# A change to a kernel

A Trainium2 kernel in raw Bass for eight cores. Each change is traced through the code before it is run; then its result is given, and at the end why.

## The inputs

From the reference program:

~~~python
kernel_name = 'mk_seq_postln_d1_jaxref_1024_58aef8'
def setup_inputs(seed: int = 0):
    np.random.seed(seed)
    _w = jnp.asarray
    def _L0_attn_setup():
        import jax, jax.numpy as jnp
        import numpy as np
        B, S, D, H = (2, 2048, 1024, 16)
        HD = D // H
        def _rope_cos_sin(seq_len, head_dim, base=10000.0):
            i = jnp.arange(head_dim // 2, dtype=jnp.float32)
            theta = base ** (-2.0 * i / head_dim)
            m = jnp.arange(seq_len, dtype=jnp.float32)
            ang = jnp.outer(m, theta)
            return (jnp.cos(ang), jnp.sin(ang))
        def _apply_rope(x, cos, sin):
            xr = x[..., 0::2]
            xi = x[..., 1::2]
            c = cos[None, :, None, :]
            s = sin[None, :, None, :]
            out_r = xr * c - xi * s
            out_i = xr * s + xi * c
            return jnp.stack([out_r, out_i], axis=-1).reshape(x.shape)
        key = jax.random.key(seed)
        ks = jax.random.split(key, 7)
        sc = 1.0 / np.sqrt(D)
        return {'x': jax.random.normal(ks[0], (B, S, D), dtype=jnp.float32), 'wq_w': jax.random.normal(ks[1], (D, D), dtype=jnp.float32) * sc, 'wq_b': jax.random.normal(ks[2], (D,), dtype=jnp.float32) * 0.01, 'wk_w': jax.random.normal(ks[3], (D, D), dtype=jnp.float32) * sc, 'wk_b': jax.random.normal(ks[4], (D,), dtype=jnp.float32) * 0.01, 'wv_w': jax.random.normal(ks[5], (D, D), dtype=jnp.float32) * sc, 'wv_b': jax.random.normal(ks[6], (D,), dtype=jnp.float32) * 0.01}
    _L0_attn_in = _L0_attn_setup()
    def _L0_ffn_setup():
        import jax, jax.numpy as jnp
        import numpy as np
        FP8_MAX = 448.0
        SCALE = 1.0
        _FP8_DTYPE = getattr(jnp, 'float8_e4m3fn', jnp.float16)
        def quantize_e4m3(t, scale):
            return jnp.clip(t / scale, -FP8_MAX, FP8_MAX).astype(_FP8_DTYPE)
        key = jax.random.key(seed)
        kx, kw = jax.random.split(key)
        B, N, C, F = (8, 4096, 1024, 1024)
        x = jax.random.normal(kx, (B, N, C), dtype=jnp.float32)
        weight = jax.random.normal(kw, (F, C), dtype=jnp.float32) * 0.02
        bias = jnp.zeros((F,), dtype=jnp.float32)
        return {'x': x, 'weight': weight, 'bias': bias}
    _L0_ffn_in = _L0_ffn_setup()
    _d = {
        "L0_attn_x": _L0_attn_in["x"],
        "L0_attn_wq_w": _L0_attn_in["wq_w"],
        "L0_attn_wq_b": _L0_attn_in["wq_b"],
        "L0_attn_wk_w": _L0_attn_in["wk_w"],
        "L0_attn_wk_b": _L0_attn_in["wk_b"],
        "L0_attn_wv_w": _L0_attn_in["wv_w"],
        "L0_attn_wv_b": _L0_attn_in["wv_b"],
        "L0_ffn_weight": _L0_ffn_in["weight"],
        "L0_ffn_bias": _L0_ffn_in["bias"],
    }
    _x0 = _d["L0_attn_x"]
    _d["L0_attn_x"] = jax.random.normal(jax.random.fold_in(jax.random.key(seed), 1), (8, 2048, 1024), dtype=_x0.dtype)
    del _x0
    return _d
~~~

## The kernel

This version passes the check below.

~~~python
import numpy as np
import ml_dtypes
import concourse.bass as bass
import concourse.mybir as mybir
from concourse.bass_utils import run_bass_kernel_spmd
from contextlib import ExitStack
F32 = mybir.dt.float32
BF16 = mybir.dt.bfloat16
F8 = mybir.dt.float8e4
AF = mybir.ActivationFunctionType
ALU = mybir.AluOpType
B, S, D, H, HD = 8, 2048, 1024, 16, 64
NT = S // 128
NC = D // 128
NP = H // 2
SHIFT = -8.0
EPS = 1e-5
SWAP = [k ^ 1 for k in range(32)]
NB = 32
NSTEP = NB * NT
SPLIT = 30
def block_of(b):
    return b // 8, (b % 8) // 2, b % 2
JOBS = []
JIDX = {}
FILL = {}
JEND = {}
MMS = {"K": 8, "Q": 8, "V": 16, "T": 4, "F": 8}
def place(job, n0, n1):
    j = len(JOBS)
    JOBS.append(job)
    JIDX[job] = j
    total = MMS[job[0]]
    lo = 0
    for n in range(n0, n1):
        hi = total * (n - n0 + 1) // (n1 - n0)
        if hi > lo:
            FILL.setdefault(n, []).append((j, lo, hi))
            lo = hi
    JEND[j] = n1 - 1
def place_run(jobs, n0, n1):
    ticks = 8 * len(jobs)
    t = 0
    for n in range(n0, n1):
        end = ticks * (n - n0 + 1) // (n1 - n0)
        while t < end:
            job, lo = jobs[t // 8], t % 8
            hi = min(8, lo + end - t)
            w = MMS[job[0]] // 8
            if lo == 0:
                JIDX[job] = len(JOBS)
                JOBS.append(job)
            j = JIDX[job]
            FILL.setdefault(n, []).append((j, lo * w, hi * w))
            t += hi - lo
            if hi == 8:
                JEND[j] = n
for _n, _jobs in ((-1, [("K", 0, 0), ("Q", 0, 0)]), (0, [("V", 0, 0), ("V", 0, 1)]), (1, [("K", 1, 0)]),
                  (2, [("Q", 1, 0), ("K", 0, 1)]), (3, [("V", 0, 2), ("V", 0, 3)]), (4, [("K", 1, 1)]),
                  (5, [("Q", 0, 1)]), (6, [("K", 0, 2)]), (7, [("V", 0, 4), ("V", 0, 5)]), (8, [("K", 1, 2)]),
                  (9, [("Q", 1, 1)]), (10, [("K", 0, 3)]), (11, [("V", 0, 6), ("V", 0, 7)]), (12, [("K", 1, 3)])):
    for _job in _jobs:
        place(_job, _n, _n + 1)
FIRST = len(JOBS)
_run = [("Q", _p, _c) for _c in (2, 3) for _p in (0, 1)]
for _g in range(1, 4):
    _run += [("K", 2 * _g, _c) for _c in range(4)] + [("Q", 2 * _g, 0)] + [("V", _g, _i) for _i in range(8)]
    _run += [("K", 2 * _g + 1, _c) for _c in range(4)] + [("Q", 2 * _g + 1, 0)]
    _run += [("Q", _p, _c) for _c in range(1, 4) for _p in (2 * _g, 2 * _g + 1)]
place_run(_run, 13, 428)
LAST_QKV = len(JOBS) - 1
GROUPS = []
BN1, Y1, BN2, OUT, RS1, RS2 = {}, {}, {}, {}, {}, {}
def at(table, n, what):
    table.setdefault(n, []).append(what)
def layernorm1(tiles, bn, rs, y):
    GROUPS.append(tuple(tiles))
    at(RS1, rs, len(GROUPS) - 1)
    for k, t in enumerate(tiles):
        at(BN1, bn + k, t)
        at(Y1, y + k, t)
def transpose(t, n):
    place(("T", t, 0), n, n + 1)
    place(("T", t, 1), n, n + 1)
def second(t, bn, rs, out):
    at(BN2, bn, t)
    at(RS2, rs, t)
    at(OUT, out, t)
for _t, _n in ((0, 418), (2, 424), (4, 450), (6, 456), (8, 481), (10, 484), (12, 498)):
    layernorm1((_t, _t + 1), _n, _n + 3, _n + 4)
transpose(0, 432)
transpose(1, 434)
_n = 436
for _t in range(6):
    place_run([("F", _t, 0), ("F", _t, 1)], _n, _n + 8)
    _n += 8
    transpose(_t + 2, _n - 1)
place_run([("F", 6, 0), ("F", 6, 1)], 484, 490)
transpose(8, 490)
place_run([("F", 7, 0), ("F", 7, 1)], 490, 495)
transpose(9, 495)
for _t, _n in ((8, 495), (9, 500), (10, 504)):
    place_run([("F", _t, 0), ("F", _t, 1)], _n, _n + (5 if _t == 8 else 4))
    transpose(_t + 2, _n + (5 if _t == 8 else 4))
place_run([("F", 11, 0), ("F", 11, 1)], 508, 512)
transpose(13, 512)
place(("F", 12, 0), 512, 513)
place(("F", 12, 1), 514, 515)
place(("F", 13, 0), 515, 516)
place(("F", 13, 1), 516, 517)
for _t in range(12):
    _n = JEND[JIDX["F", _t, 1]]
    second(_t, _n + 1, _n + 3, _n + 4)
second(12, 517, 518, 519)
second(13, 518, 519, 520)
TAIL = 14
for _t in (14, 15):
    layernorm1((_t,), 514, 515, 516)
    transpose(_t, 518)
for _k, _t in enumerate((14, 15)):
    for _c2 in range(2):
        place(("F", _t, _c2), 519 + _k, 520 + _k)
    second(_t, 521 + _k, 522 + _k, 523 + _k)
NEND = 527
EVAC = {}
for _j in range(len(JOBS)):
    at(EVAC, JEND[_j], _j)
GROUP_OF = {t: gi for gi, ts in enumerate(GROUPS) for t in ts}
def on_act(j):
    kind = JOBS[j][0]
    return (j < FIRST and kind in "KQ") or (kind == "T" and JOBS[j][1] >= TAIL and JOBS[j][2] == 1)
def in_scores(j):
    return JOBS[j][0] == "T" and JOBS[j][1] >= TAIL
BANK, BEFORE = {}, {}
_turn = [j for j in range(len(JOBS)) if not in_scores(j)]
for _k, _j in enumerate(_turn):
    BANK[_j] = _k % 2
    BEFORE[_j] = _turn[_k - 2] if _k >= 2 else None
DVE_EVACS = np.cumsum([0 if on_act(j) else 1 for j in range(len(JOBS))]).tolist()
ACT_EVACS = np.cumsum([1 if on_act(j) else 0 for j in range(len(JOBS))]).tolist()
UNITS = [j for j, job in enumerate(JOBS) if job[0] in "KQ"]
UNIT = {JOBS[j]: u for u, j in enumerate(UNITS)}
PV_AT = {}
for _n in range(NSTEP + 2):
    _b, _kt = _n // NT, _n % NT
    if _b == 0 or _kt < 2 or _kt > 4 or _n >= NSTEP:
        PV_AT[_n] = [_n - 2] if _n >= 2 else []
    else:
        PV_AT[_n] = {2: [], 3: [_n - 3], 4: [_n - 3, _n - 2]}[_kt]
NORM_AT = {16 * (b + 1) + 1: b for b in range(NB)}
NRM_READ, NRM_DONE = [], []
for _b in range(NB):
    _base = NRM_DONE[-1] if _b else 0
    NRM_READ.append(_base + (3 if _b >= SPLIT else 2))
    NRM_DONE.append(NRM_READ[-1] + 1)
NQ = 16
QUANT_AT = {70 + 20 * q: q for q in range(NQ)}
def needs(t):
    return 24 + 2 * (t // 4) + 1 if t < 12 else 30 + (t - 12) // 2
def q_read(g, hp, c):
    return 16 * (8 * g + 2 * c + hp + 1)
def build_nc():
    nc = bass.Bass("TRN2", target_bir_lowering=False)
    def hin(name, shape, dt=F32):
        return nc.dram_tensor(name, list(shape), dt, kind="ExternalInput").ap()
    x_h = hin("x", (4, 128, 4, D))
    xt_h = hin("xTc", (4, 128, NC, 512))
    wq_h = hin("wqg", (NP, 128, NC, 128))
    wk_h = hin("wkg", (NP, 128, NC, 128))
    wv_h = hin("wvg", (4, 128, NC, 256))
    wf_h = hin("wfh", (NQ, 128, 512))
    bq_h = hin("bq", (128, 8))
    bk_h = hin("bk", (128, 8))
    bv_h = hin("bvrep", (128, D))
    bf_h = hin("bfrep", (128, D))
    tab_h = hin("tab", (128, 4, 2, 512), BF16)
    eyb_h = hin("eyebf", (128, 128), BF16)
    out_h = nc.dram_tensor("out", [S, D], F32, kind="ExternalOutput").ap()
    base = 16512
    top = [base]
    def sb(name, shape, dt=F32, offset=None):
        size = int(np.prod(shape[1:])) * {F32: 4, BF16: 2, F8: 1}[dt]
        if offset is None:
            offset = top[0]
            top[0] += (size + 31) // 32 * 32
        return nc.alloc_sbuf_tensor_at(name, list(shape), dt, offset=offset)
    eyebf = sb("eyebf_s", (128, 128), BF16)
    eye8 = sb("eye8", (128, 128), F8)
    bq_s = sb("bq_s", (128, 8))
    bk_s = sb("bk_s", (128, 8))
    rc_s = sb("rc_s", (128, 8))
    bn = sb("bn", (128, 8, 12))
    mv = sb("mv", (128, 8, 2))
    lnv = sb("lnv", (128, 8))
    rstd = sb("rstd", (128, 8))
    nmr = sb("nmr", (128, 8))
    xr = sb("xr", (128, NT, D))
    xT_at = top[0]
    xT = sb("xT", (128, 4, NC, 512), BF16)
    kT = sb("kT", (128, 2, 2, S), BF16)
    qT = sb("qT", (128, 2, S), BF16)
    va = sb("va", (128, 2, NT, 260), BF16)
    tab = sb("tab_s", (128, 4, 2, 512), BF16)
    PT = sb("PT", (128, 4, 1024), BF16)
    wk = sb("wk", (128, 2, NC, 128), BF16)
    wq = sb("wq", (128, 2, NC, 128), BF16)
    wv = sb("wv", (128, NC, 256), BF16)
    wfq = sb("wfq", (128, NC, D), BF16)
    bv_s = sb("bv_s", (128, D))
    wst = sb("wst", (128, 2, 512))
    w16 = sb("w16", (128, 512))
    w8 = sb("w8", (128, 3, 512), F8)
    wd = sb("wd", (128, 512), BF16)
    on_s = sb("on_s", (128, 512))
    raw = sb("raw", (128, 2, 512), BF16)
    t1 = sb("t1", (128, 2, 512), BF16)
    t2 = sb("t2", (128, 2, 512), BF16)
    t3 = sb("t3", (128, 2, 512), BF16)
    assert top[0] <= 229344, top[0]
    bf_s = sb("bf_s", (128, D), offset=xT_at)
    zf = sb("zf", (128, 4, D), offset=xT_at + 4096)
    yq8 = sb("yq8", (128, 2, D), F8, offset=xT_at + 20480)
    yqT = sb("yqT", (128, 2, NC, 128), BF16, offset=xT_at + 22528)
    with ExitStack() as ctx:
        ps_sc = ctx.enter_context(nc.psum_tensor("ps_sc", [128, 2, 1024], F32))
        ps_pv = ctx.enter_context(nc.psum_tensor("ps_pv", [128, 2, 512], F32))
        ps_j = ctx.enter_context(nc.psum_tensor("ps_j", [128, 2, 512], F32))
        def sem(name):
            return ctx.enter_context(nc.semaphore(name))
        ld_bias, ld_eye, ld_bf, ld_wv, ld_bvr = map(sem, ("ld_bias", "ld_eye", "ld_bf", "ld_wv", "ld_bvr"))
        ld_bv0 = sem("ld_bv0")
        ld_tab = [sem("ld_tab%d" % c) for c in range(4)]
        ld_wk = [sem("ld_wk%d" % c) for c in range(2)]
        ld_wq = [sem("ld_wq%d" % c) for c in range(2)]
        ld_x0b = sem("ld_x0b")
        ld_x = [sem("ld_x%d" % c) for c in range(4)]
        ld_xr = [sem("ld_xr%d" % c) for c in range(4)]
        ld_wf = [sem("ld_wf%d" % c) for c in range(2)]
        ones_ok, eye8_ok = map(sem, ("ones_ok", "eye8_ok"))
        job_mm, dve_out, act_out = map(sem, ("job_mm", "dve_out", "act_out"))
        rope = sem("rope")
        sc_done, exp_done, pv_done, nrm = map(sem, ("sc_done", "exp_done", "pv_done", "nrm"))
        wq_dve = sem("wq_dve")
        bn1, rs1, y_ok, yq_pool, yq_dve, ybf = map(sem, ("bn1", "rs1", "y_ok", "yq_pool", "yq_dve", "ybf"))
        bn2, rs2, nm_ok, o_act = map(sem, ("bn2", "rs2", "nm_ok", "o_act"))
        st_out = [sem("st_out%d" % c) for c in range(4)]
        block = ctx.enter_context(nc.Block())
        def bank_of(j):
            if in_scores(j):
                _, t, half = JOBS[j]
                return ps_sc.ap()[:, t - TAIL, half * 512:half * 512 + 512]
            return ps_j.ap()[:, BANK[j], :]
        def evicted(e, j):
            if on_act(j):
                e.wait_ge(act_out, ACT_EVACS[j])
            else:
                e.wait_ge(dve_out, DVE_EVACS[j])
        def bank_free(e, j):
            if in_scores(j):
                e.wait_ge(exp_done, NSTEP)
            elif BEFORE[j] is not None:
                evicted(e, BEFORE[j])
        def yq_ready(e, i):
            if i < TAIL:
                e.wait_ge(yq_pool, i + 1)
            else:
                e.wait_ge(yq_dve, i - TAIL + 1)
        @block.sync
        def _(e):
            e.dma_start(out=bk_s[:], in_=bk_h).then_inc(ld_bias, 16)
            e.dma_start(out=bq_s[:], in_=bq_h).then_inc(ld_bias, 16)
            e.wait_ge(ld_wk[0], 16)
            e.dma_start(out=tab[:, 0], in_=tab_h[:, 0]).then_inc(ld_tab[0], 16)
            e.wait_ge(ld_wq[0], 16)
            e.dma_start(out=bv_s[:, 0:256], in_=bv_h[:, 0:256]).then_inc(ld_bv0, 16)
            e.wait_ge(ld_wq[1], 16)
            e.dma_start(out=tab[:, 1], in_=tab_h[:, 1]).then_inc(ld_tab[1], 16)
            e.wait_ge(ld_x[1], 16)
            e.dma_start(out=tab[:, 2], in_=tab_h[:, 2]).then_inc(ld_tab[2], 16)
            e.wait_ge(ld_x[2], 16)
            e.dma_start(out=tab[:, 3], in_=tab_h[:, 3]).then_inc(ld_tab[3], 16)
            e.wait_ge(ld_x[3], 16)
            e.dma_start(out=bv_s[:, 256:1024], in_=bv_h[:, 256:1024]).then_inc(ld_bvr, 16)
            e.dma_start(out=eyebf[:], in_=eyb_h).then_inc(ld_eye, 16)
            def load_wf(q):
                if q >= 2:
                    e.wait_ge(wq_dve, 6 * (q - 2) + 4)
                e.dma_start(out=wst[:, q % 2, :], in_=wf_h[q]).then_inc(ld_wf[q % 2], 16)
            e.wait_ge(sc_done, 40)
            load_wf(0)
            load_wf(1)
            for q in range(2, NQ):
                load_wf(q)
            e.wait_ge(job_mm, LAST_QKV + 1)
            e.dma_start(out=bf_s[:], in_=bf_h).then_inc(ld_bf, 16)
            for i in range(NT):
                e.wait_ge(o_act, i + 1)
                e.dma_start(out=out_h[i * 128:(i + 1) * 128, :], in_=zf[:, i % 4, :]).then_inc(st_out[i % 4], 16)
            for c in range(4):
                e.wait_ge(st_out[c], 64)
        @block.gpsimd
        def _(e):
            e.dma_start(out=wk[:, 0], in_=wk_h[0]).then_inc(ld_wk[0], 16)
            e.dma_start(out=xT[:, 0, 0:4], in_=xt_h[0, :, 0:4]).then_inc(ld_x[0], 16)
            e.dma_start(out=xT[:, 0, 4:8], in_=xt_h[0, :, 4:8]).then_inc(ld_x0b, 16)
            e.dma_start(out=wq[:, 0], in_=wq_h[0]).then_inc(ld_wq[0], 16)
            e.dma_start(out=wv[:], in_=wv_h[0]).then_inc(ld_wv, 16)
            e.dma_start(out=wk[:, 1], in_=wk_h[1]).then_inc(ld_wk[1], 16)
            e.dma_start(out=wq[:, 1], in_=wq_h[1]).then_inc(ld_wq[1], 16)
            e.memset(va.ap().rearrange("p b t (h d) -> p (b t h) d", d=65)[:, :, 64:65], 1.0).then_inc(ones_ok, 1)
            for c in range(1, 4):
                e.dma_start(out=xT[:, c], in_=xt_h[c]).then_inc(ld_x[c], 16)
            for c in range(4):
                e.dma_start(out=xr[:, 4 * c:4 * c + 4, :], in_=x_h[c]).then_inc(ld_xr[c], 16)
            def load_k(p):
                e.wait_ge(job_mm, JIDX["K", p - 2, 3] + 1)
                e.dma_start(out=wk[:, p % 2], in_=wk_h[p]).then_inc(ld_wk[p % 2], 16)
            def load_q(p):
                e.wait_ge(job_mm, JIDX["Q", p - 2, 3] + 1)
                e.dma_start(out=wq[:, p % 2], in_=wq_h[p]).then_inc(ld_wq[p % 2], 16)
            for g in range(1, 4):
                load_k(2 * g)
                e.wait_ge(job_mm, JIDX["V", g - 1, 7] + 1)
                e.dma_start(out=wv[:], in_=wv_h[g]).then_inc(ld_wv, 16)
                load_k(2 * g + 1)
                load_q(2 * g)
                load_q(2 * g + 1)
            for gi, ts in enumerate(GROUPS):
                for i in ts:
                    e.wait_ge(y_ok, i + 1)
                    if i < TAIL:
                        if i >= 2:
                            e.wait_ge(job_mm, JIDX["T", i - 2, 1] + 1)
                        e.tensor_copy(yq8[:, i % 2, :], xr[:, i, :], saturate=False).then_inc(yq_pool, 1)
                if gi == 0:
                    e.wait_ge(ld_bf, 16)
                for i in ts:
                    if i < TAIL:
                        e.wait_ge(yq_pool, i + 1)
                    e.tensor_add(xr[:, i, :], xr[:, i, :], bf_s[:]).then_inc(ybf, 1)
        @block.tensor
        def _(e):
            e.wait_ge(ones_ok, 1)
            def job_part(j, lo, hi):
                job = JOBS[j]
                kind, total = job[0], MMS[job[0]]
                ps = bank_of(j)
                if lo == 0:
                    bank_free(e, j)
                if kind in "KQ":
                    _, p, c = job
                    w = wk if kind == "K" else wq
                    if lo == 0:
                        e.wait_ge(ld_wk[p % 2] if kind == "K" else ld_wq[p % 2], 16 * (p // 2 + 1))
                        e.wait_ge(ld_x[c], 16)
                    for cc in range(lo, hi):
                        if c == 0 and cc == 4:
                            e.wait_ge(ld_x0b, 16)
                        i = e.matmul(ps, w[:, p % 2, cc, :], xT[:, c, cc, :],
                                     start=(cc == 0), stop=(cc == NC - 1))
                elif kind == "V":
                    _, g, v = job
                    if lo == 0:
                        e.wait_ge(ld_wv, 16 * (g + 1))
                        e.wait_ge(ld_x[v // 2], 16)
                    for m in range(lo, hi):
                        st, cc = 2 * v + m // 8, m % 8
                        i = e.matmul(ps[:, (m // 8) * 256:(m // 8 + 1) * 256],
                                     xT[:, st // 4, cc, (st % 4) * 128:(st % 4 + 1) * 128], wv[:, cc, :],
                                     start=(m == 0), stop=(m == 15), skip_group_check=True)
                elif kind == "T":
                    _, t, half = job
                    if lo == 0:
                        yq_ready(e, t)
                        e.wait_ge(eye8_ok, 1)
                    for m in range(lo, hi):
                        ct = 4 * half + m
                        i = e.matmul(ps[:, m * 128:(m + 1) * 128], yq8[:, t % 2, ct * 128:(ct + 1) * 128],
                                     eye8[:], start=True, stop=True)
                else:
                    _, t, c2 = job
                    if lo == 0:
                        evicted(e, JIDX["T", t, 0])
                        evicted(e, JIDX["T", t, 1])
                        e.wait_ge(wq_dve, 6 * NQ)
                    for cc in range(lo, hi):
                        i = e.matmul(ps, yqT[:, t % 2, cc, :], wfq[:, cc, c2 * 512:(c2 + 1) * 512],
                                     start=(cc == 0), stop=(cc == NC - 1))
                if hi == total:
                    i.then_inc(job_mm, 1)
            def scores(n):
                b, kt = n // NT, n % NT
                g, qc, hp = block_of(b)
                if n >= 2:
                    e.wait_ge(exp_done, n - 1)
                if b < SPLIT:
                    if kt == 0:
                        e.wait_ge(rope, 4 * (UNIT["Q", 2 * g + hp, qc] + 1))
                    if kt % 4 == 0 and qc == 0:
                        e.wait_ge(rope, 4 * (UNIT["K", 2 * g + hp, kt // 4] + 1))
                    for half in range(2):
                        r0 = half * 64
                        i = e.matmul(ps_sc[:, n % 2, half * 512:(half + 1) * 512],
                                     kT[r0:r0 + 64, g % 2, hp, kt * 128:(kt + 1) * 128],
                                     qT[r0:r0 + 64, hp, qc * 512:qc * 512 + 512],
                                     start=True, stop=True, tile_position=(r0, 0))
                else:
                    q0 = 1536 + 256 * (b - SPLIT)
                    if kt == 0:
                        e.wait_ge(rope, 4 * (UNIT["Q", 2 * g, qc] + 1))
                        e.wait_ge(rope, 4 * (UNIT["Q", 2 * g + 1, qc] + 1))
                    for m in range(4):
                        pr, half = m // 2, m % 2
                        r0 = half * 64
                        i = e.matmul(ps_sc[:, n % 2, half * 512 + pr * 256:half * 512 + pr * 256 + 256],
                                     kT[r0:r0 + 64, g % 2, pr, kt * 128:(kt + 1) * 128],
                                     qT[r0:r0 + 64, pr, q0:q0 + 256],
                                     start=True, stop=True, tile_position=(r0, 0))
                i.then_inc(sc_done, 1)
            def pv(n):
                b, kt = n // NT, n % NT
                g, qc, hp = block_of(b)
                e.wait_ge(exp_done, n + 1)
                if kt == 0 and b:
                    e.wait_ge(nrm, NRM_READ[b - 1])
                if kt % 2 == 0 and b % 8 == 0:
                    evicted(e, JIDX["V", g, kt // 2])
                for half in range(2):
                    for t in range(4):
                        h = 2 * (hp if b < SPLIT else t // 2) + half
                        i = e.matmul(ps_pv[:, half, t * 65:t * 65 + 65],
                                     PT[:, n % 4, half * 512 + t * 128:half * 512 + (t + 1) * 128],
                                     va[:, g % 2, kt, h * 65:h * 65 + 65],
                                     start=(kt == 0 and t == 0), stop=(kt == NT - 1 and t == 3),
                                     skip_group_check=True)
                i.then_inc(pv_done, 1)
            for n in range(-1, NEND):
                if 0 <= n < NSTEP:
                    scores(n)
                for j, lo, hi in FILL.get(n, ()):
                    job_part(j, lo, hi)
                for m in PV_AT.get(n, ()):
                    pv(m)
        @block.scalar
        def _(e):
            def rstd_of(mv_sem, mv_count, s0, k, rs_sem, rs_count):
                e.wait_ge(mv_sem, mv_count)
                e.activation(lnv[:, s0:s0 + k], mv[:, s0:s0 + k, 1], AF.Ln, bias=EPS, scale=1.0).then_inc(rs_sem, 1)
                e.wait_ge(rs_sem, rs_count + 1)
                e.activation(rstd[:, s0:s0 + k], lnv[:, s0:s0 + k], AF.Exp, bias=0.0, scale=-0.5).then_inc(rs_sem, 1)
            for n in range(-1, NEND):
                if 0 <= n < NSTEP:
                    e.wait_ge(sc_done, n + 1)
                    if n >= 4:
                        e.wait_ge(pv_done, n - 3)
                    e.activation(PT[:, n % 4, :], ps_sc[:, n % 2, :], AF.Exp,
                                 bias=SHIFT, scale=0.125).then_inc(exp_done, 1)
                for j in EVAC.get(n, ()):
                    if on_act(j):
                        e.wait_ge(job_mm, j + 1)
                        if JOBS[j][0] == "T":
                            _, t, half = JOBS[j]
                            e.wait_ge(job_mm, JIDX["F", t - 2, 1] + 1)
                            e.activation(yqT.ap()[:, t % 2, 4 * half:4 * half + 4, :],
                                         bank_of(j).rearrange("p (c t) -> p c t", t=128),
                                         AF.Copy, bias=0.0, scale=1.0).then_inc(act_out, 1)
                        else:
                            kind, p, c = JOBS[j]
                            u = UNIT[JOBS[j]]
                            if u == 0:
                                e.wait_ge(ld_bias, 32)
                            if u >= 2:
                                e.wait_ge(rope, 4 * (u - 2) + 2)
                            bias_s = bk_s if kind == "K" else bq_s
                            e.activation(raw[:, u % 2, :], bank_of(j), AF.Identity,
                                         bias=bias_s[:, p:p + 1], scale=1.0).then_inc(act_out, 1)
                for gi in RS1.get(n, ()):
                    ts = GROUPS[gi]
                    rstd_of(bn1, 3 * (ts[-1] + 1), ts[0] % 4, len(ts), rs1, 2 * gi)
                for t in RS2.get(n, ()):
                    rstd_of(bn2, 3 * (t + 1), 4 + t % 4, 1, rs2, 2 * t)
                for i in OUT.get(n, ()):
                    s = 4 + i % 4
                    e.wait_ge(nm_ok, i + 1)
                    e.activation(zf[:, i % 4, :], zf[:, i % 4, :], AF.Identity,
                                 bias=nmr[:, s:s + 1], scale=rstd[:, s:s + 1]).then_inc(o_act, 1)
        @block.vector
        def _(e):
            def evac(j):
                job = JOBS[j]
                kind = job[0]
                ps = bank_of(j)
                e.wait_ge(job_mm, j + 1)
                if kind in "KQ":
                    _, p, c = job
                    u = UNIT[job]
                    e.wait_ge(rope, 4 * (u - 2) + 2)
                    bias_s = bk_s if kind == "K" else bq_s
                    e.tensor_scalar_add(raw[:, u % 2, :], ps, bias_s[:, p:p + 1]).then_inc(dve_out, 1)
                elif kind == "V":
                    _, g, v = job
                    if g == 0:
                        e.wait_ge(ld_bv0, 16)
                    else:
                        e.wait_ge(ld_bvr, 16)
                    if g >= 2:
                        e.wait_ge(pv_done, 128 * (g - 1))
                    e.wait_ge(ones_ok, 1)
                    dst = va.ap()[:, g % 2, 2 * v:2 * v + 2, :].rearrange("p t (h d) -> p t h d", d=65)[:, :, :, 0:64]
                    bv = bv_s.ap()[:, g * 256:(g + 1) * 256].rearrange("p (o h d) -> p o h d", o=1, d=64)
                    e.tensor_add(dst, ps.rearrange("p (t h d) -> p t h d", t=2, d=64),
                                 bv.to_broadcast([128, 2, 4, 64])).then_inc(dve_out, 1)
                elif kind == "T":
                    _, t, half = job
                    if t >= 2:
                        e.wait_ge(job_mm, JIDX["F", t - 2, 1] + 1)
                    e.tensor_copy(yqT.ap()[:, t % 2, 4 * half:4 * half + 4, :],
                                  ps.rearrange("p (c t) -> p c t", t=128)).then_inc(dve_out, 1)
                else:
                    _, t, c2 = job
                    e.wait_ge(ybf, t + 1)
                    if t >= 4:
                        e.wait_ge(st_out[t % 4], 16 * (t // 4))
                    e.tensor_add(zf[:, t % 4, c2 * 512:(c2 + 1) * 512], ps,
                                 xr[:, t, c2 * 512:(c2 + 1) * 512]).then_inc(dve_out, 1)
            def rope_unit(u):
                kind, p, c = JOBS[UNITS[u]]
                g = p // 2
                evicted(e, UNITS[u])
                e.wait_ge(ld_tab[c], 16)
                if u >= 2:
                    e.wait_ge(rope, 4 * (u - 1))
                e.tensor_mul(t1[:, u % 2, :], raw[:, u % 2, :], tab[:, c, 0, :]).then_inc(rope, 1)
                e.tensor_mul(t2[:, u % 2, :], raw[:, u % 2, :], tab[:, c, 1, :]).then_inc(rope, 1)
                e.wait_ge(rope, 4 * u + 2)
                e.stream_shuffle(t3.ap()[:, u % 2, :].bitcast(F32), t2.ap()[:, u % 2, :].bitcast(F32),
                                 mask=SWAP).then_inc(rope, 1)
                e.wait_ge(rope, 4 * u + 3)
                if kind == "K":
                    if g >= 2:
                        e.wait_ge(sc_done, 128 * (g - 1))
                    dst = kT[:, g % 2, p % 2, c * 512:(c + 1) * 512]
                else:
                    if g >= 1:
                        e.wait_ge(sc_done, q_read(g - 1, p % 2, c))
                    dst = qT[:, p % 2, c * 512:(c + 1) * 512]
                e.tensor_add(dst, t1[:, u % 2, :],
                             t3[:, u % 2, :]).then_inc(rope, 1)
            def norm(b):
                g, qc, hp = block_of(b)
                k = NRM_DONE[b - 1] if b else 0
                rc = rc_s.ap().rearrange("p (h t one) -> p h t one", h=2, one=1)
                acc = ps_pv.ap()[:, :, 0:260].rearrange("p h (t d) -> p h t d", d=65)
                e.wait_ge(pv_done, (b + 1) * NT)
                if b:
                    e.wait_ge(nrm, k)
                e.reciprocal(rc, acc[:, :, :, 64:65]).then_inc(nrm, 1)
                e.wait_ge(nrm, k + 1)
                if b < SPLIT:
                    on = on_s.ap().rearrange("p (h t d) -> p h t d", h=2, t=4)
                    e.tensor_mul(on, acc[:, :, :, 0:64], rc.to_broadcast([128, 2, 4, 64])).then_inc(nrm, 1)
                    e.wait_ge(nrm, k + 2)
                    e.wait_ge(ld_xr[qc], 16)
                    c0 = (4 * g + 2 * hp) * 64
                    xsl = xr.ap()[:, qc * 4:qc * 4 + 4, c0:c0 + 128].rearrange("p t (h d) -> p h t d", h=2)
                    e.tensor_add(xsl, xsl, on).then_inc(nrm, 1)
                else:
                    on = on_s.ap().rearrange("p (q r h d) -> p h r q d", q=2, r=2, h=2)
                    for h in range(2):
                        e.tensor_mul(on[:, h], acc[:, h, :, 0:64].rearrange("p (r q) d -> p r q d", r=2),
                                     rc[:, h].rearrange("p (r q) one -> p r q one", r=2).to_broadcast(
                                         [128, 2, 2, 64])).then_inc(nrm, 1)
                    e.wait_ge(nrm, k + 3)
                    t0 = 12 + 2 * (b - SPLIT)
                    xsl = xr[:, t0:t0 + 2, g * 256:(g + 1) * 256]
                    e.tensor_add(xsl, xsl, on_s.ap().rearrange("p (q c) -> p q c", q=2)).then_inc(nrm, 1)
            def quant(q):
                w = wst[:, q % 2, :]
                k = 6 * q
                e.wait_ge(ld_wf[q % 2], 16 * (q // 2 + 1))
                if q:
                    e.wait_ge(wq_dve, k)
                e.tensor_scalar(w16[:], w, 0.0625, 28.0, ALU.mult, ALU.min).then_inc(wq_dve, 1)
                e.tensor_scalar(w8[:, 0, :], w, 1.0, -1.0, ALU.min, ALU.max, saturate=False).then_inc(wq_dve, 1)
                e.wait_ge(wq_dve, k + 1)
                e.tensor_scalar(w8[:, 1, :], w16[:], -28.0, 1.0, ALU.max, ALU.mult,
                                saturate=False).then_inc(wq_dve, 1)
                e.tensor_scalar(w8[:, 2, :], w16[:], 0.0625, -0.0625, ALU.min, ALU.max,
                                saturate=False).then_inc(wq_dve, 1)
                e.wait_ge(wq_dve, k + 4)
                e.tensor_sub(wd[:], w8[:, 1, :], w8[:, 2, :]).then_inc(wq_dve, 1)
                e.wait_ge(wq_dve, k + 5)
                e.scalar_tensor_tensor(wfq[:, q // 2, (q % 2) * 512:(q % 2 + 1) * 512], wd[:], 16.0, w8[:, 0, :],
                                       ALU.mult, ALU.add).then_inc(wq_dve, 1)
            def bn_tile(src, slot, done, count):
                e.bn_stats(bn[:, slot, 0:6], src[:, 0:512]).then_inc(done, 1)
                e.bn_stats(bn[:, slot, 6:12], src[:, 512:1024]).then_inc(done, 1)
                e.wait_ge(done, count + 2)
                e.bn_aggr(mv[:, slot, :], bn[:, slot, :]).then_inc(done, 1)
            def first_norm(i):
                s = i % 4
                e.wait_ge(rs1, 2 * (GROUP_OF[i] + 1))
                if i >= TAIL:
                    e.wait_ge(job_mm, JIDX["T", i - 2, 1] + 1)
                    e.tensor_scalar(yq8[:, i % 2, :], xr[:, i, :], mv[:, s, 0:1], rstd[:, s:s + 1],
                                    ALU.subtract, ALU.mult, saturate=False).then_inc(yq_dve, 1)
                    e.wait_ge(yq_dve, i - TAIL + 1)
                e.tensor_scalar(xr[:, i, :], xr[:, i, :], mv[:, s, 0:1], rstd[:, s:s + 1],
                                ALU.subtract, ALU.mult).then_inc(y_ok, 1)
            for n in range(-1, NEND):
                for j in EVAC.get(n, ()):
                    if not on_act(j):
                        evac(j)
                    if j in UNITS and n not in NORM_AT:
                        rope_unit(UNITS.index(j))
                if n in NORM_AT:
                    norm(NORM_AT[n])
                    for j in EVAC.get(n, ()):
                        if j in UNITS:
                            rope_unit(UNITS.index(j))
                if n == 60:
                    e.wait_ge(ld_eye, 16)
                    e.tensor_copy(eye8[:], eyebf[:], saturate=False).then_inc(eye8_ok, 1)
                if n in QUANT_AT:
                    quant(QUANT_AT[n])
                for i in BN1.get(n, ()):
                    e.wait_ge(nrm, NRM_DONE[needs(i)])
                    if i >= 4:
                        e.wait_ge(y_ok, i - 3)
                    bn_tile(xr[:, i, :], i % 4, bn1, 3 * i)
                for i in Y1.get(n, ()):
                    first_norm(i)
                for i in BN2.get(n, ()):
                    evicted(e, JIDX["F", i, 1])
                    if i >= 4:
                        e.wait_ge(o_act, i - 3)
                    bn_tile(zf[:, i % 4, :], 4 + i % 4, bn2, 3 * i)
                for i in OUT.get(n, ()):
                    s = 4 + i % 4
                    e.wait_ge(rs2, 2 * (i + 1))
                    e.scalar_tensor_tensor(nmr[:, s:s + 1], mv[:, s, 0:1], -1.0, rstd[:, s:s + 1],
                                           ALU.mult, ALU.mult).then_inc(nm_ok, 1)
    return nc
def _host_prep(L0_attn_wq_w, L0_attn_wq_b, L0_attn_wk_w, L0_attn_wk_b,
               L0_attn_wv_w, L0_attn_wv_b, L0_ffn_weight, L0_ffn_bias):
    def columns(w, width):
        a = np.asarray(w).T.reshape(NC, 128, D // width, width)
        return np.ascontiguousarray(a.transpose(2, 1, 0, 3))
    wqg = columns(L0_attn_wq_w, 128)
    wkg = columns(L0_attn_wk_w, 128)
    wvg = columns(L0_attn_wv_w, 256)
    wfT = np.asarray(L0_ffn_weight).T.reshape(NC, 128, 2, 512)
    wfh = np.ascontiguousarray(wfT.transpose(0, 2, 1, 3).reshape(NQ, 128, 512))
    bq = np.ascontiguousarray(np.asarray(L0_attn_wq_b).reshape(8, 128).T)
    bk = np.ascontiguousarray(np.asarray(L0_attn_wk_b).reshape(8, 128).T)
    bvrep = np.ascontiguousarray(np.broadcast_to(np.asarray(L0_attn_wv_b)[None, :], (128, D)))
    bfrep = np.ascontiguousarray(np.broadcast_to(np.asarray(L0_ffn_bias)[None, :], (128, D)))
    i = np.arange(HD // 2, dtype=np.float32)
    theta = (np.float32(10000.0) ** (np.float32(-2.0) * i / np.float32(HD))).astype(np.float32)
    m = np.arange(S, dtype=np.float32)
    ang = np.outer(m, theta).astype(np.float32)
    d = np.arange(128) % HD
    cos = np.cos(ang).astype(np.float32).T[d // 2].reshape(128, 4, 512)
    sign = np.where(d % 2 == 0, np.float32(1.0), np.float32(-1.0))[:, None, None]
    sin = sign * np.sin(ang).astype(np.float32).T[d // 2].reshape(128, 4, 512)
    tab = np.ascontiguousarray(np.stack([cos, sin], axis=2).astype(ml_dtypes.bfloat16))
    eyebf = np.eye(128, dtype=ml_dtypes.bfloat16)
    return dict(wqg=wqg, wkg=wkg, wvg=wvg, wfh=wfh, bq=bq, bk=bk, bvrep=bvrep, bfrep=bfrep,
                tab=tab, eyebf=eyebf)
def kernel(L0_attn_x, L0_attn_wq_w, L0_attn_wq_b, L0_attn_wk_w, L0_attn_wk_b,
           L0_attn_wv_w, L0_attn_wv_b, L0_ffn_weight, L0_ffn_bias):
    shared = _host_prep(L0_attn_wq_w, L0_attn_wq_b, L0_attn_wk_w, L0_attn_wk_b,
                        L0_attn_wv_w, L0_attn_wv_b, L0_ffn_weight, L0_ffn_bias)
    x = np.asarray(L0_attn_x, dtype=np.float32)
    nc = build_nc()
    in_maps = []
    for b in range(B):
        m = dict(shared)
        m["x"] = np.ascontiguousarray(x[b].reshape(4, 4, 128, D).transpose(0, 2, 1, 3))
        m["xTc"] = np.ascontiguousarray(x[b].reshape(4, 512, NC, 128).transpose(0, 3, 2, 1))
        in_maps.append(m)
    res = run_bass_kernel_spmd(nc, in_maps, core_ids=list(range(B)))
    out = np.stack([np.asarray(r["out"]) for r in res.results], axis=0)
    return out.astype(np.float32)
~~~

## The check

Each version is built for the chip and then run in the instruction-level simulator with its race detector on. The run must end, and the outputs must be finite and agree with the reference within bounds. A version can fail by a data race, a semaphore race, a deadlock, NaN or inf, wrong values, a read of memory that it has not written, or a refusal by the build. The simulator fills memory that was never written with NaN and refuses most reads of bytes that still belong to an earlier tile. The race detector takes semaphore waits and drains, with what follows from them, as order. Queue order serves between TensorE's matmuls and transposes, except in the row-tile case below; on another engine it does not order a compute instruction's write after an earlier compute instruction's read, whatever the distance. It also counts as data races, when nothing orders them, two engines on one PSUM bank and 32-partition quadrant, reads included; two matmuls from different row tiles of one tiling mode into one bank and quadrant; and two Pool instructions in which different Q7 cores both read or both write the same 16 partitions, the cores being counted from each operand's start partition. A wait on an engine's compute instruction covers its earlier compute instructions. Most reads of SBUF or PSUM bytes last written under another tensor's name are refused, padding included.

## Change 1, to the kernel above

~~~diff
--- before.py
+++ after.py
@@ -18,9 +18,15 @@
 SWAP = [k ^ 1 for k in range(32)]
 NB = 32
 NSTEP = NB * NT
-SPLIT = 30
+SPLIT = 28
 def block_of(b):
-    return b // 8, (b % 8) // 2, b % 2
+    if b < 16:
+        return b // 8, (b % 8) // 2, b % 2
+    if b < SPLIT:
+        return 2 + b % 4 // 2, (b - 16) // 4, b % 2
+    return 2 + b % 2, 3, (b - SPLIT) // 2
+def q_block(p, c):
+    return 8 * (p // 2) + 2 * c + p % 2 if p < 4 else 16 + 4 * c + p - 4
 JOBS = []
 JIDX = {}
 FILL = {}
@@ -63,12 +69,16 @@
         place(_job, _n, _n + 1)
 FIRST = len(JOBS)
 _run = [("Q", _p, _c) for _c in (2, 3) for _p in (0, 1)]
-for _g in range(1, 4):
+for _g in (1, 2):
     _run += [("K", 2 * _g, _c) for _c in range(4)] + [("Q", 2 * _g, 0)] + [("V", _g, _i) for _i in range(8)]
     _run += [("K", 2 * _g + 1, _c) for _c in range(4)] + [("Q", 2 * _g + 1, 0)]
-    _run += [("Q", _p, _c) for _c in range(1, 4) for _p in (2 * _g, 2 * _g + 1)]
-place_run(_run, 13, 428)
-LAST_QKV = len(JOBS) - 1
+    if _g == 1:
+        _run += [("Q", _p, _c) for _c in range(1, 4) for _p in (2, 3)]
+place_run(_run, 13, 256)
+_run = [("K", 6, _c) for _c in range(4)] + [("Q", 6, 0)] + [("V", 3, _i) for _i in range(8)]
+_run += [("K", 7, _c) for _c in range(4)] + [("Q", 7, 0)]
+place_run(_run, 256, 304)
+place_run([("Q", _p, 1) for _p in range(4, 8)], 304, 332)
 GROUPS = []
 BN1, Y1, BN2, OUT, RS1, RS2 = {}, {}, {}, {}, {}, {}
 def at(table, n, what):
@@ -86,33 +96,41 @@
     at(BN2, bn, t)
     at(RS2, rs, t)
     at(OUT, out, t)
-for _t, _n in ((0, 418), (2, 424), (4, 450), (6, 456), (8, 481), (10, 484), (12, 498)):
-    layernorm1((_t, _t + 1), _n, _n + 3, _n + 4)
-transpose(0, 432)
-transpose(1, 434)
-_n = 436
-for _t in range(6):
-    place_run([("F", _t, 0), ("F", _t, 1)], _n, _n + 8)
-    _n += 8
-    transpose(_t + 2, _n - 1)
-place_run([("F", 6, 0), ("F", 6, 1)], 484, 490)
-transpose(8, 490)
-place_run([("F", 7, 0), ("F", 7, 1)], 490, 495)
-transpose(9, 495)
-for _t, _n in ((8, 495), (9, 500), (10, 504)):
-    place_run([("F", _t, 0), ("F", _t, 1)], _n, _n + (5 if _t == 8 else 4))
-    transpose(_t + 2, _n + (5 if _t == 8 else 4))
-place_run([("F", 11, 0), ("F", 11, 1)], 508, 512)
-transpose(13, 512)
-place(("F", 12, 0), 512, 513)
-place(("F", 12, 1), 514, 515)
-place(("F", 13, 0), 515, 516)
-place(("F", 13, 1), 516, 517)
+for _t, _n in ((0, 322), (2, 330), (4, 386), (6, 396), (8, 450), (10, 458), (12, 482)):
+    layernorm1((_t, _t + 1), _n, _n + 4, _n + 5)
+def tile(t, n, a, b):
+    for half in range(2):
+        place(("T", t + 1, half), n, n + a)
+        place(("F", t, half), n + a, n + a + b)
+        n += a + b
+place(("T", 0, 0), 333, 335)
+place(("T", 0, 1), 335, 337)
+tile(0, 337, 2, 4)
+place(("Q", 4, 2), 349, 353)
+tile(1, 353, 2, 4)
+place(("Q", 5, 2), 365, 369)
+tile(2, 369, 2, 4)
+for _k, _q in enumerate((("Q", 6, 2), ("Q", 7, 2), ("Q", 4, 3), ("Q", 5, 3))):
+    place(_q, 381 + 4 * _k, 385 + 4 * _k)
+tile(3, 398, 2, 4)
+tile(4, 410, 3, 4)
+tile(5, 424, 3, 4)
+tile(6, 438, 3, 4)
+place(("Q", 6, 3), 452, 456)
+place(("Q", 7, 3), 456, 460)
+tile(7, 462, 2, 3)
+tile(8, 472, 2, 3)
+tile(9, 482, 2, 3)
+tile(10, 492, 1, 3)
+tile(11, 500, 1, 2)
+tile(12, 506, 1, 2)
+place(("F", 13, 0), 512, 513)
+place(("F", 13, 1), 514, 515)
 for _t in range(12):
     _n = JEND[JIDX["F", _t, 1]]
-    second(_t, _n + 1, _n + 3, _n + 4)
-second(12, 517, 518, 519)
-second(13, 518, 519, 520)
+    second(_t, _n + 1, _n + 4, _n + 5)
+second(12, 515, 516, 517)
+second(13, 517, 518, 519)
 TAIL = 14
 for _t in (14, 15):
     layernorm1((_t,), 514, 515, 516)
@@ -154,11 +172,9 @@
     NRM_READ.append(_base + (3 if _b >= SPLIT else 2))
     NRM_DONE.append(NRM_READ[-1] + 1)
 NQ = 16
-QUANT_AT = {70 + 20 * q: q for q in range(NQ)}
+QUANT_AT = {60 + 12 * q: q for q in range(NQ)}
 def needs(t):
-    return 24 + 2 * (t // 4) + 1 if t < 12 else 30 + (t - 12) // 2
-def q_read(g, hp, c):
-    return 16 * (8 * g + 2 * c + hp + 1)
+    return 19 + 4 * (t // 4) if t < 12 else 29 + 2 * ((t - 12) // 2)
 def build_nc():
     nc = bass.Bass("TRN2", target_bir_lowering=False)
     def hin(name, shape, dt=F32):
@@ -198,15 +214,17 @@
     xT_at = top[0]
     xT = sb("xT", (128, 4, NC, 512), BF16)
     kT = sb("kT", (128, 2, 2, S), BF16)
-    qT = sb("qT", (128, 2, S), BF16)
+    qT = sb("qT", (128, 8, 512), BF16)
     va = sb("va", (128, 2, NT, 260), BF16)
     tab = sb("tab_s", (128, 4, 2, 512), BF16)
     PT = sb("PT", (128, 4, 1024), BF16)
     wk = sb("wk", (128, 2, NC, 128), BF16)
-    wq = sb("wq", (128, 2, NC, 128), BF16)
+    wq = sb("wq", (128, 4, NC, 128), BF16)
+    wv_at = top[0]
     wv = sb("wv", (128, NC, 256), BF16)
     wfq = sb("wfq", (128, NC, D), BF16)
     bv_s = sb("bv_s", (128, D))
+    wst_at = top[0]
     wst = sb("wst", (128, 2, 512))
     w16 = sb("w16", (128, 512))
     w8 = sb("w8", (128, 3, 512), F8)
@@ -217,10 +235,10 @@
     t2 = sb("t2", (128, 2, 512), BF16)
     t3 = sb("t3", (128, 2, 512), BF16)
     assert top[0] <= 229344, top[0]
-    bf_s = sb("bf_s", (128, D), offset=xT_at)
-    zf = sb("zf", (128, 4, D), offset=xT_at + 4096)
-    yq8 = sb("yq8", (128, 2, D), F8, offset=xT_at + 20480)
-    yqT = sb("yqT", (128, 2, NC, 128), BF16, offset=xT_at + 22528)
+    zf = sb("zf", (128, 4, D), offset=xT_at)
+    bf_s = sb("bf_s", (128, D), offset=wv_at)
+    yqT = sb("yqT", (128, 2, NC, 128), BF16, offset=wst_at)
+    yq8 = sb("yq8", (128, 2, D), F8, offset=wst_at + 4096)
     with ExitStack() as ctx:
         ps_sc = ctx.enter_context(nc.psum_tensor("ps_sc", [128, 2, 1024], F32))
         ps_pv = ctx.enter_context(nc.psum_tensor("ps_pv", [128, 2, 512], F32))
@@ -231,7 +249,7 @@
         ld_bv0 = sem("ld_bv0")
         ld_tab = [sem("ld_tab%d" % c) for c in range(4)]
         ld_wk = [sem("ld_wk%d" % c) for c in range(2)]
-        ld_wq = [sem("ld_wq%d" % c) for c in range(2)]
+        ld_wq = [sem("ld_wq%d" % c) for c in range(4)]
         ld_x0b = sem("ld_x0b")
         ld_x = [sem("ld_x%d" % c) for c in range(4)]
         ld_xr = [sem("ld_xr%d" % c) for c in range(4)]
@@ -291,7 +309,7 @@
             load_wf(1)
             for q in range(2, NQ):
                 load_wf(q)
-            e.wait_ge(job_mm, LAST_QKV + 1)
+            e.wait_ge(job_mm, JIDX["V", 3, 7] + 1)
             e.dma_start(out=bf_s[:], in_=bf_h).then_inc(ld_bf, 16)
             for i in range(NT):
                 e.wait_ge(o_act, i + 1)
@@ -316,8 +334,9 @@
                 e.wait_ge(job_mm, JIDX["K", p - 2, 3] + 1)
                 e.dma_start(out=wk[:, p % 2], in_=wk_h[p]).then_inc(ld_wk[p % 2], 16)
             def load_q(p):
-                e.wait_ge(job_mm, JIDX["Q", p - 2, 3] + 1)
-                e.dma_start(out=wq[:, p % 2], in_=wq_h[p]).then_inc(ld_wq[p % 2], 16)
+                if p >= 4:
+                    e.wait_ge(job_mm, JIDX["Q", p - 4, 3] + 1)
+                e.dma_start(out=wq[:, p % 4], in_=wq_h[p]).then_inc(ld_wq[p % 4], 16)
             for g in range(1, 4):
                 load_k(2 * g)
                 e.wait_ge(job_mm, JIDX["V", g - 1, 7] + 1)
@@ -325,6 +344,7 @@
                 load_k(2 * g + 1)
                 load_q(2 * g)
                 load_q(2 * g + 1)
+            e.wait_ge(wq_dve, 6 * NQ)
             for gi, ts in enumerate(GROUPS):
                 for i in ts:
                     e.wait_ge(y_ok, i + 1)
@@ -349,14 +369,17 @@
                     bank_free(e, j)
                 if kind in "KQ":
                     _, p, c = job
-                    w = wk if kind == "K" else wq
+                    w = wk[:, p % 2] if kind == "K" else wq[:, p % 4]
                     if lo == 0:
-                        e.wait_ge(ld_wk[p % 2] if kind == "K" else ld_wq[p % 2], 16 * (p // 2 + 1))
+                        if kind == "K":
+                            e.wait_ge(ld_wk[p % 2], 16 * (p // 2 + 1))
+                        else:
+                            e.wait_ge(ld_wq[p % 4], 16 * (p // 4 + 1))
                         e.wait_ge(ld_x[c], 16)
                     for cc in range(lo, hi):
                         if c == 0 and cc == 4:
                             e.wait_ge(ld_x0b, 16)
-                        i = e.matmul(ps, w[:, p % 2, cc, :], xT[:, c, cc, :],
+                        i = e.matmul(ps, w[:, cc, :], xT[:, c, cc, :],
                                      start=(cc == 0), stop=(cc == NC - 1))
                 elif kind == "V":
                     _, g, v = job
@@ -402,10 +425,10 @@
                         r0 = half * 64
                         i = e.matmul(ps_sc[:, n % 2, half * 512:(half + 1) * 512],
                                      kT[r0:r0 + 64, g % 2, hp, kt * 128:(kt + 1) * 128],
-                                     qT[r0:r0 + 64, hp, qc * 512:qc * 512 + 512],
+                                     qT[r0:r0 + 64, q_block(2 * g + hp, qc) % 8, :],
                                      start=True, stop=True, tile_position=(r0, 0))
                 else:
-                    q0 = 1536 + 256 * (b - SPLIT)
+                    q0 = 256 * hp
                     if kt == 0:
                         e.wait_ge(rope, 4 * (UNIT["Q", 2 * g, qc] + 1))
                         e.wait_ge(rope, 4 * (UNIT["Q", 2 * g + 1, qc] + 1))
@@ -414,7 +437,7 @@
                         r0 = half * 64
                         i = e.matmul(ps_sc[:, n % 2, half * 512 + pr * 256:half * 512 + pr * 256 + 256],
                                      kT[r0:r0 + 64, g % 2, pr, kt * 128:(kt + 1) * 128],
-                                     qT[r0:r0 + 64, pr, q0:q0 + 256],
+                                     qT[r0:r0 + 64, q_block(2 * g + pr, qc) % 8, q0:q0 + 256],
                                      start=True, stop=True, tile_position=(r0, 0))
                 i.then_inc(sc_done, 1)
             def pv(n):
@@ -423,7 +446,7 @@
                 e.wait_ge(exp_done, n + 1)
                 if kt == 0 and b:
                     e.wait_ge(nrm, NRM_READ[b - 1])
-                if kt % 2 == 0 and b % 8 == 0:
+                if kt % 2 == 0 and b in (0, 8, 16, 18):
                     evicted(e, JIDX["V", g, kt // 2])
                 for half in range(2):
                     for t in range(4):
@@ -514,6 +537,8 @@
                     _, t, half = job
                     if t >= 2:
                         e.wait_ge(job_mm, JIDX["F", t - 2, 1] + 1)
+                    elif t == 0:
+                        e.wait_ge(wq_dve, 6 * NQ)
                     e.tensor_copy(yqT.ap()[:, t % 2, 4 * half:4 * half + 4, :],
                                   ps.rearrange("p (c t) -> p c t", t=128)).then_inc(dve_out, 1)
                 else:
@@ -542,8 +567,8 @@
                     dst = kT[:, g % 2, p % 2, c * 512:(c + 1) * 512]
                 else:
                     if g >= 1:
-                        e.wait_ge(sc_done, q_read(g - 1, p % 2, c))
-                    dst = qT[:, p % 2, c * 512:(c + 1) * 512]
+                        e.wait_ge(sc_done, 16 * (q_block(p, c) - 7))
+                    dst = qT[:, q_block(p, c) % 8, :]
                 e.tensor_add(dst, t1[:, u % 2, :],
                              t3[:, u % 2, :]).then_inc(rope, 1)
             def norm(b):
@@ -571,7 +596,7 @@
                                      rc[:, h].rearrange("p (r q) one -> p r q one", r=2).to_broadcast(
                                          [128, 2, 2, 64])).then_inc(nrm, 1)
                     e.wait_ge(nrm, k + 3)
-                    t0 = 12 + 2 * (b - SPLIT)
+                    t0 = 12 + 2 * hp
                     xsl = xr[:, t0:t0 + 2, g * 256:(g + 1) * 256]
                     e.tensor_add(xsl, xsl, on_s.ap().rearrange("p (q c) -> p q c", q=2)).then_inc(nrm, 1)
             def quant(q):
@@ -618,7 +643,7 @@
                     for j in EVAC.get(n, ()):
                         if j in UNITS:
                             rope_unit(UNITS.index(j))
-                if n == 60:
+                if n == 50:
                     e.wait_ge(ld_eye, 16)
                     e.tensor_copy(eye8[:], eyebf[:], saturate=False).then_inc(eye8_ok, 1)
                 if n in QUANT_AT:
~~~

### Trace

1. Hunks in diff order.
 - `SPLIT = 28`, new `block_of`, `q_block`: block order and qT slots.
 - Job runs: QKV placement over 13–256, 256–304 and 304–332.
 - LayerNorm, T, F and late Q placement: JOBS order, FILL, EVAC, BN1, Y1, RS and OUT steps.
 - `QUANT_AT`, `needs`; `q_read` dropped.
 - SBUF: qT `(128, 8, 512)`, wq four slots; zf over xT, bf_s over wv, yqT over wst, yq8 over w16.
 - `ld_wq` has four semaphores; the bf_s load waits for V(3,7).
 - `load_q`, Pool wait on `wq_dve`, matmul weight views.
 - Score and PV operands and waits, T evacuation wait, rope wait, `t0`, eye8 at step 50.

2. Space. From 16512, the small tensors add 1024, giving 17536. xr 83072, xT 115840, kT 132224, qT 140416, va 157056, tab 165248, PT 173440, wk 177536, wq (8192) 185728, wv 189824, wfq 206208, bv_s 210304, wst 214400, w16 216448, w8 217984, wd 219008, on_s 221056, raw 223104, t1 225152, t2 227200, t3 229248. The assert allows 229344, so 96 bytes remain.

3. Block map. b=16..19 give (2,0,0), (2,0,1), (3,0,0), (3,0,1); b=27 gives (3,2,1); b=28..31 give (2,3,0), (3,3,0), (2,3,1), (3,3,1). For c<3, `q_block(p,c)` = 16+4c+p-4 is exactly the reading block. At c=3 it is 28..31, but block 28 reads q_blocks 28 and 29, and block 31 reads 30 and 31. Every (group, query, head) is covered once. For the split, `t0 = 12 + 2 * hp` and `q0 = 256 * hp` agree: blocks 28 and 29 write tiles 12, 13; blocks 30 and 31 write 14, 15.

4. Is a qT slot overwritten early? Slot qb%8 was last read by block qb-8. The rope waits `sc_done, 16 * (q_block(p, c) - 7)`, which covers blocks through qb-8. Q(2,0): 16, block 0. Q(4,0): 144, block 8. Q(7,3): 384, block 23. All previous occupants have qb at most 23, where block and q_block coincide. The writes are safe and the waits are met long before their steps (step 459 for Q(7,3)).

5. Are the operands ready without a cycle? The first run has 46 jobs in 243 steps, about 5.3 each. Q(1,3) ends near 34; K2 starts there; K(3,3) ends near 124, Q(3,0) near 129 for block 9 at 144; Q(3,3) near 161 for block 15. Q(5,0) ends at 255 for step 272. The second run does three ticks a step: K6 and Q(6,0) by 269, V3 by 290, K7 and Q(7,0) by 303. Block 18 starts at 288 and block 19 at 304; `scores(304)` waits for a rope traced at step 303, which needs no later PE work. Q(4,1) ends at 310 for 320, Q(7,1) at 331 for 368, Q(4,2) at 352 for 384, Q(7,3) at 459 for 464. K ropes wait 128 or 256 scores, and groups 2 and 3 then keep kT slots 0 and 1 to the end. K6's first evacuation is at 258, with scores through 257 issued before. V3 waits 256 PVs, the last of which is at step 257, while V(3,0) ends near 271. `b in (0, 8, 16, 18)` are the first blocks of the four groups, so all va reads are gated.

6. Weight slots. `load_q(2)` and `load_q(3)` fill never-used slots 2 and 3; `load_q(4..7)` wait Q(p-4,3). Pool's order before `load_q(6)` asks K(4,3), V(2,7), K(5,3) and Q(2,3), all issued on PE before Q(6,0). Counts `16 * (p // 4 + 1)` are 16, then 32 after a PE read of the first. No mixed increments meet a wait.

7. zf is 4·1024·4 = 16384 bytes, exactly xT chunks 0 and 1. Does a late Q read them? Those after 332 have c = 2 or 3. The last readers of chunks 0 and 1 are K7/Q(7,0)/V3 and Q(7,1) at 331. F(0,0) is evacuated at 342 after `job_mm`, whose job is behind these in JOBS; the Trainium skill says matmuls complete in program order on TensorE. Closed by `e.wait_ge(job_mm, j + 1)`.

8. bf_s equals wv's 4096 bytes; its load waits for V(3,7), the last wv reader. yqT is 4096 bytes, exactly wst; yq8 is 2048, exactly w16. The last quant is at 60+12·15 = 240, before y at 327. Pool waits `wq_dve, 6 * NQ` before yq8, the DVE waits it at T(0), and the later writers inherit it through their chains. The last wst DMA is covered by quant's `ld_wf` wait. PE reads yq8 after yq_pool or yq_dve, and yqT after evacuation, so each name is written before it is read.

9. LayerNorm dependencies. Norm b runs at 16(b+1)+1. `needs` gives 19, 23, 27, 29, 31, hence 321, 385, 449, 481, 513; BN1 runs at 322, 386, 450, 482, 514, later each time in DVE order. y for tile 0 is 327, tile 4 391, tile 8 455, tile 12 487. Slot reuse holds by `y_ok, i - 3`.

10. T and F order. T(0) 333–337, tile(0) to 349, Q to 353, tile(1) to 365, Q to 369, tile(2) to 381, Qs to 397, tile(3) 398–410, tiles 4–6 to 452, Qs to 460, tile(7) 462–472, tiles 8–12 to 512, F(13) at 512 and 514, T(14), T(15) at 518. Job indices thus ascend in issue order, so `job_mm` counts name the right jobs. T(4) at 398 needs y at 391, T(8) at 462 needs 455, T(12) at 500 needs 487. Pool's copy i waits T(i-2,1): copy 13 waits T(11,1) at 496 and T(13) is at 506. T(t+1) may precede F(t), but they use opposite yqT slots and evacuation waits F(t-1,1). There is no cycle.

11. Could the output ring stall? F(12,0) evacuates at 508 and needs tile 8 stored: F(8,1) ends 481, OUT at 486. F(13,0) at 512 needs tile 9, OUT 496; F(15) at 520 needs tile 11, OUT 510. BN2 runs in tile order (506, 515, 517, 521, 522), so nm_ok and rs2 counts hold. Tail: RS1 at 515, y at 516, RS2(12) at 516, OUT(12) at 517, all after their producers.

12. PSUM. Banks alternate over `_turn` and `bank_free` waits the job two back; scores and PV keep their own banks. New matmul shapes are 64-row tiles with 512 or 256 columns and unchanged row-tile banks per half. `wq[:, p % 4]` then `w[:, cc, :]` is the same 128×128 view.

13. eye8 at step 50 waits ld_eye, which Sync issues before its `sc_done, 40` wait, so no cycle. Dropped `LAST_QKV` and `q_read` have no remaining users.

14. No fault was found. The riskiest new access is zf's write over xT while Q projections are still due; it closes on chunks 2 and 3 lying past byte 16384 and on the `job_mm` wait. The forecast is a pass.

Verdict before the run: it passes the check (chance of passing: 88 in 100).

### Result

The version passed the check.

## Why change 1 passed

A near version deadlocked:

~~~text
DeadlockException: Deadlock detected!
simulate(): machine quiescent with 5 timeline(s) still parked — deadlock:
  Core 0: PE waits for PL, PL waits for PE.
  Core 0: PE is stuck at I-4509 (EventSemaphore, just before kernel.py:376): ld_wq0 (Sem112) is 48 and must be >= 64. PL I-209 (DMACopy, kernel.py:337) would add 16, but comes 1 instruction after I-208, where PL is stuck.
  Core 0: PL is stuck at I-208 (EventSemaphore, just before kernel.py:337): job_mm (Sem127) is 70 and must be >= 107. PE I-4558 (Matmult, kernel.py:376) would add 1, but comes 49 instructions after I-4509, where PE is stuck; 89 more instructions would add to it.
[cut]
~~~

From that version to this one (the hunks that bear on the fault; 3 others are left out):

~~~diff
--- before.py
+++ after.py
@@ -119,5 +119,4 @@
 place(("Q", 6, 3), 452, 456)
 place(("Q", 7, 3), 456, 460)
-LAST_QKV = len(JOBS) - 1
 tile(7, 462, 2, 3)
 tile(8, 472, 2, 3)
@@ -221,8 +220,10 @@
     PT = sb("PT", (128, 4, 1024), BF16)
     wk = sb("wk", (128, 2, NC, 128), BF16)
-    wq = sb("wq", (128, 2, NC, 128), BF16)
+    wq = sb("wq", (128, 4, NC, 128), BF16)
+    wv_at = top[0]
     wv = sb("wv", (128, NC, 256), BF16)
     wfq = sb("wfq", (128, NC, D), BF16)
     bv_s = sb("bv_s", (128, D))
+    wst_at = top[0]
     wst = sb("wst", (128, 2, 512))
     w16 = sb("w16", (128, 512))
@@ -249,5 +250,5 @@
         ld_tab = [sem("ld_tab%d" % c) for c in range(4)]
         ld_wk = [sem("ld_wk%d" % c) for c in range(2)]
-        ld_wq = [sem("ld_wq%d" % c) for c in range(2)]
+        ld_wq = [sem("ld_wq%d" % c) for c in range(4)]
         ld_x0b = sem("ld_x0b")
         ld_x = [sem("ld_x%d" % c) for c in range(4)]
@@ -309,5 +310,5 @@
             for q in range(2, NQ):
                 load_wf(q)
-            e.wait_ge(job_mm, LAST_QKV + 1)
+            e.wait_ge(job_mm, JIDX["V", 3, 7] + 1)
             e.dma_start(out=bf_s[:], in_=bf_h).then_inc(ld_bf, 16)
             for i in range(NT):
@@ -334,6 +335,7 @@
                 e.dma_start(out=wk[:, p % 2], in_=wk_h[p]).then_inc(ld_wk[p % 2], 16)
             def load_q(p):
-                e.wait_ge(job_mm, JIDX["Q", p - 2, 3] + 1)
-                e.dma_start(out=wq[:, p % 2], in_=wq_h[p]).then_inc(ld_wq[p % 2], 16)
+                if p >= 4:
+                    e.wait_ge(job_mm, JIDX["Q", p - 4, 3] + 1)
+                e.dma_start(out=wq[:, p % 4], in_=wq_h[p]).then_inc(ld_wq[p % 4], 16)
             for g in range(1, 4):
                 load_k(2 * g)
@@ -367,12 +370,15 @@
                 if kind in "KQ":
                     _, p, c = job
-                    w = wk if kind == "K" else wq
+                    w = wk[:, p % 2] if kind == "K" else wq[:, p % 4]
                     if lo == 0:
-                        e.wait_ge(ld_wk[p % 2] if kind == "K" else ld_wq[p % 2], 16 * (p // 2 + 1))
+                        if kind == "K":
+                            e.wait_ge(ld_wk[p % 2], 16 * (p // 2 + 1))
+                        else:
+                            e.wait_ge(ld_wq[p % 4], 16 * (p // 4 + 1))
                         e.wait_ge(ld_x[c], 16)
                     for cc in range(lo, hi):
                         if c == 0 and cc == 4:
                             e.wait_ge(ld_x0b, 16)
-                        i = e.matmul(ps, w[:, p % 2, cc, :], xT[:, c, cc, :],
+                        i = e.matmul(ps, w[:, cc, :], xT[:, c, cc, :],
                                      start=(cc == 0), stop=(cc == NC - 1))
                 elif kind == "V":
~~~

The easiest place to break is the refill of the query weights. This change issues `("Q", 6, 0)` right after K(6,3), while `("Q", 4, 3)` now comes after tile 2.

The near version kept two `wq` slots, and its `load_q` waited for `JIDX["Q", p - 2, 3] + 1`. Counting JOBS, Q(6,0) is job 70 and Q(4,3) is job 106. The message shows exactly this: PE needs `ld_wq0` at 64, which is 16 * (6 // 2 + 1), and it stands at 48. Pool's DMA would supply the missing 16, but Pool waits for `job_mm` 107 with 70 reached. PE issues in order, so job 106 cannot precede job 70, and the cycle closes.

Here `wq` has four slots and `e.wait_ge(job_mm, JIDX["Q", p - 4, 3] + 1)` asks only for Q(2,3), job 46, thus `job_mm` 47. `ld_wq[p % 4]` with `16 * (p // 4 + 1)` matches the new slots. Pool's waits ahead of that load, the latest being for K(5,3), job 64, are also below job 70.

A second cycle, not run, is gone too. Loading `bf_s` after `LAST_QKV + 1` would have waited for Q(7,3), while F(0,0)'s evacuation waits `ybf`, which needs that load, and PE needs that bank first. It now waits for `JIDX["V", 3, 7] + 1`.

The deciding rule, a wait placed before its own supplier in queue order, comes from the code and the message.

On a chip. No chip run of this version is shown, and a pass in the simulator leaves that open.

The trace in hindsight. The forecast was right. Step 6 decided it: it names the waits on K(4,3), V(2,7), K(5,3) and Q(2,3) before `load_q(6)` and places all of them before Q(6,0). Recounted, these are jobs 51, 60, 64 and 46 against 70. Step 8 covers the `bf_s` load, which waits for V(3,7), job 78, before any F job. The space total of 229248, the qT waits of 16, 144 and 384, and the placement steps recount as stated. The pass settles, for the simulator, the overlays of steps 7 and 8 and the output ring of step 11.

To carry over. When jobs are reordered across weight slots, compare the job index in each reload's wait with the index of the first job that needs the reload. The awaited job must come earlier in the tensor queue, as must every wait ahead of the reload on the loading queue.
